# A change to a kernel

A Trainium2 kernel in raw Bass. Each change is traced through the code before it is run; then its result is given, and at the end why.

## The inputs

From the reference program:

~~~python
kernel_name = 'mk_conv_attn_hybrid_d4_conv_nhwc128_r4_1b296e'
~~~

The reference program's inputs, by name, type and shape:

~~~text
x: float32 [16, 56, 56, 32]
L0_conv_w_qkv: float32 [32, 384]
L0_conv_pos_emb: float32 [13, 13]
L0_conv_w_out: float32 [128, 32]
L0_conv_b_out: float32 [32]
L1_conv_router: float32 [64, 10, 32]
L1_conv_bo_time: float32 [32]
L1_conv_bo_send: float32 [32]
L1_conv_bo_recv: float32 [32]
L1_conv_g1: float32 [32]
L1_conv_be1: float32 [32]
L1_conv_g2: float32 [32]
L1_conv_be2: float32 [32]
L1_conv_g3: float32 [32]
L1_conv_be3: float32 [32]
L1_conv_g4: float32 [32]
L1_conv_be4: float32 [32]
L1_conv_W1a: float32 [32, 128]
L1_conv_b1a: float32 [128]
L1_conv_W2a: float32 [128, 32]
L1_conv_b2a: float32 [32]
L1_conv_W1b: float32 [32, 128]
L1_conv_b1b: float32 [128]
L1_conv_W2b: float32 [128, 32]
L1_conv_b2b: float32 [32]
L2_attn_W_Q: float32 [32, 32]
L2_attn_W_K: float32 [32, 32]
L2_attn_W_V: float32 [32, 32]
L2_ffn_gate_w: float32 [16, 32]
L2_ffn_gate_b: float32 [16]
L2_ffn_weight1: float32 [16, 33, 128]
L2_ffn_weight2: float32 [16, 129, 32]
L3_attn_Wq: float32 [32, 32]
L3_attn_Wk: float32 [32, 32]
L3_attn_Wv: float32 [32, 32]
L3_ffn_gate_w: float32 [16, 32]
L3_ffn_gate_b: float32 [16]
L3_ffn_weight1: float32 [16, 33, 128]
L3_ffn_weight2: float32 [16, 129, 32]
~~~

## The kernel

This version passes the check below. Parts that the changes do not touch are left out, as marked.

~~~python
from contextlib import ExitStack
import concourse.bass as bass
from concourse import mybir
from concourse.alu_op_type import AluOpType as ALU
class Shared:
    pass
F32, BF16, I32 = mybir.dt.float32, mybir.dt.bfloat16, mybir.dt.int32
ACT = mybir.ActivationFunctionType
AX = mybir.AxisListType
P = 128
C = 32
S = 56 * 56
NT = -(-S // P)
LAST = S - (NT - 1) * P
NEG = -1e30
def make_constants(nc, ctx):
    def sb(name, shape, dt):
        return ctx.enter_context(nc.sbuf_tensor(name, shape, dt))
    k = Shared()
    k.ident = sb("ident", [P, P], F32)
# ... lines 21 to 51 left out
    NB = m.NB
    QB = 512
# ... lines 54 to 57 left out
    RING, RE = 7, 21
    LEAD, LAG, BATCH = 28, 6, 12
    def rows(t):
        return P if t < LT else LAST
# ... lines 62 to 85 left out
        img, j, bank = SCORES[n]
        return bank[-1][0] >= QT * j
    BATCHES = []
    for img in range(NB):
# ... lines 90 to 94 left out
    NS, NM = len(SCORES), NB * sum(len(max_banks(j)) + 1 for j in range(NJ))
# ... lines 96 to 98 left out
    for img in range(NB):
# ... lines 100 to 112 left out
    for img in range(NB):
# ... lines 114 to 131 left out
    PLACE = {x: n for n, x in enumerate(BANKED)}
# ... lines 133 to 142 left out
        def sb(name, shape, dt=F32):
            return ctx.enter_context(nc.sbuf_tensor(f"{tag}_{name}", shape, dt))
        def pb(name, shape, dt=F32):
            return ctx.enter_context(nc.psum_tensor(f"{tag}_{name}", shape, dt))
        def sem(name):
            return ctx.enter_context(nc.semaphore(f"{tag}_{name}"))
# ... lines 149 to 152 left out
        MEAN, RSTD = sb("mean", [P, NT]), sb("rstd", [P, 2, NT])
# ... lines 154 to 159 left out
        NM_ = sb("nm", [P, 2, NJ, QT])
# ... lines 161 to 163 left out
        OT = sb("ot", [P, 2, QT, C])
# ... lines 165 to 168 left out
        R = [pb(f"r{i}", [P, QB]) for i in range(RING)]
        ACC = pb("acc", [P, QB])
        def bank_of(x):
            return R[PLACE[("mask", x[1]) if x[0] == "max" and x[1] in MASK_AT else x] % RING]
        w_in, w_mm, w_out = sem("w_in"), sem("w_mm"), sem("w_out")
        with nc.Block() as block:
            @block.sync
            def _(sp):
                sp.dma_start(WQ[:], wq).then_inc(w_in, 16)
                sp.dma_start(WK[:], wk).then_inc(w_in, 16)
                sp.dma_start(WV[:], wv).then_inc(w_in, 16)
            @block.tensor
            def _(pe):
                pe.wait_ge(w_in, 48)
                b = k.basis[:, 0:C]
                nc.tensor.matmul(ACC[0:C, 0:C], WQ[:], b, start=True, stop=True).then_inc(w_mm, 1)
                pe.wait_ge(w_out, 1)
                nc.tensor.matmul(ACC[0:C, 0:C], WK[:], b, start=True, stop=True).then_inc(w_mm, 1)
                pe.wait_ge(w_out, 2)
                nc.tensor.matmul(ACC[0:C, 0:C], WQB[:], WKB[:], start=True, stop=True).then_inc(w_mm, 1)
                pe.wait_ge(w_out, 3)
                nc.tensor.matmul(ACC[:, 0:C], k.basis[:], WV[:], start=True, stop=True).then_inc(w_mm, 1)
            @block.vector
            def _(dve):
                nc.vector.memset(EPS[:], eps)
                nc.vector.memset(V[:, :, :, 0:1], 1.0)
                nc.vector.memset(VR[:, :, :, 0:1], 1.0)
                nc.vector.memset(MX[:], -3.0e38)
                dve.wait_ge(w_mm, 1)
                nc.vector.tensor_copy(WQB[:], ACC[0:C, 0:C]).then_inc(w_out, 1)
                dve.wait_ge(w_mm, 2)
                nc.vector.tensor_copy(WKB[:], ACC[0:C, 0:C]).then_inc(w_out, 1)
                dve.wait_ge(w_mm, 3)
                nc.vector.tensor_scalar(A[:], ACC[0:C, None, 0:C].to_broadcast([C, QT, C]), float(C) ** -0.5, None,
                                        ALU.mult).then_inc(w_out, 1)
                dve.wait_ge(w_mm, 4)
                nc.vector.tensor_copy(WF[:, 0:C], ACC[:, 0:C]).then_inc(w_out, 1)
                for g in range(4):
                    nc.vector.tensor_copy(WF[g * C:(g + 1) * C, C:C + 1], k.ident[0:C, 0:1]).then_inc(w_out, 1)
                dve.wait_ge(w_out, 8)
                nc.vector.memset(O0[:], 0.0)
        vr_ready, v_ready = sem("vr_ready"), sem("v_ready")
        stat_step, var_ready, log_ready, root_ready = sem("stat_step"), sem("var_ready"), sem("log_ready"), sem("root_ready")
        s_full, exp_done, mask_done, pv_done = sem("s_full"), sem("exp_done"), sem("mask_done"), sem("pv_done")
        m_full, max_read, block_max, shift_in = sem("m_full"), sem("max_read"), sem("block_max"), sem("shift_in")
        item_full, item_copied, ot_ready = sem("item_full"), sem("item_copied"), sem("ot_ready")
# ... lines 215 to 217 left out
            def _(sp):
                for img in range(NB):
                    for j in range(NJ):
                        nq, r = q_tiles(j), rows(QT * j)
                        sp.wait_ge(block_max, img * NJ + j + 1)
                        for i in range(nq):
                            c = j * QB + i * P
                            for g0 in (0, C):
                                sp.dma_start(QT_[g0:g0 + 1, img % 2, c:c + r], NM_[P - r:P, img % 2, j, i:i + 1],
                                             allow_slow_non_contiguous=True).then_inc(shift_in, 16)
                        sp.wait_ge(shift_in, shifts(img, j))
# ... lines 229 to 231 left out
                def step(ins):
                    steps[0] += 1
                    ins.then_inc(stat_step, 1)
                    pool.wait_ge(stat_step, steps[0])
# ... lines 236 to 303 left out
                def bank_free(x):
                    if PLACE[x] < RING:
                        return
                    old = BANKED[PLACE[x] - RING]
                    if old[0] == "score":
                        pe.wait_ge(exp_done, old[1] + 1)
                    elif old[0] in ("max", "mask"):
                        pe.wait_ge(max_read, old[1] + 1)
                    elif old[0] == "final":
                        pe.wait_ge(ot_ready, FINAL[old] + 1)
                    else:
                        pe.wait_ge(item_copied, COPIED[old] + 1)
# ... lines 316 to 516 left out
    for _ in range(3):
# ... lines 518 to 522 left out
def token_mlps(nc, m, k, w, eps, tag):
    QD = 4
    NQ = m.NB // QD
    QB, TB = 512, 4
    NF = -(-NT // TB)
    W = NT * QD
    WIDE = [P, W, C]
    def rows(t):
        return P if t < NT - 1 else LAST
    def span(f):
        return QB * f, min(QB * (f + 1), S)
    STEPS = [(q, i, f) for i in range(2) for q in range(NQ) for f in range(NF)]
    NG = len(STEPS)
# ... lines 536 to 546 left out
    with ExitStack() as ctx:
        def sb(name, shape, dt=F32):
            return ctx.enter_context(nc.sbuf_tensor(f"{tag}_{name}", shape, dt))
        def pb(name, shape, dt=F32):
            return ctx.enter_context(nc.psum_tensor(f"{tag}_{name}", shape, dt))
        def sem(name):
            return ctx.enter_context(nc.semaphore(f"{tag}_{name}"))
        X = [sb(f"x{q}", [P, NT, QD, C]) for q in range(NQ)]
        SQ = [sb(f"sq{i}", [P, NT, QD, C]) for i in range(2)]
        MEAN, VAR, RT, TM = [sb(n, [P, W]) for n in ("mean", "var", "rt", "tm")]
        RX, RU, RZ = 3, 2, 2
        XT = [sb(f"xT{i}", [P, QB]) for i in range(RX)]
        HS = [sb(f"hs{i}", [P, QB]) for i in range(2 * QD)]
        Z = [sb(f"z{i}", [P, QB]) for i in range(RZ)]
        W1 = [sb(f"w1{n}", [P, HID]) for n in "ab"]
        W2 = [sb(f"w2{n}", [HID, C]) for n in "ab"]
# ... lines 563 to 567 left out
        BB = [sb(f"bb{n}", [P, 1]) for n in "ab"]
        B2 = [sb(f"b2{n}", [P, 1]) for n in "ab"]
# ... lines 570 to 573 left out
        U = [pb(f"u{i}", [P, QB]) for i in range(RU)]
        OB = pb("ob", [P, QB])
        LOADS = 2 * (4 * QD + 3) + len(ROW) - 1
        time_in, w_in, w_mm, w_step, w_ready = [sem(n) for n in ("time_in", "w_in", "w_mm", "w_step", "w_ready")]
        added, centred, scaled = sem("added"), sem("centred"), sem("scaled")
        squared, squared_act, sq_read, vec = sem("squared"), sem("squared_act"), sem("sq_read"), sem("vec")
        affine, grown, stored = sem("affine"), sem("grown"), sem("stored")
        tr_full, tr_read = sem("tr_full"), sem("tr_read")
        h_full, gelu_done = sem("h_full"), sem("gelu_done")
        u_full, z_done = sem("u_full"), sem("z_done")
        ob_full, x_done = sem("ob_full"), sem("x_done")
        def results(q, i):
            return (i * NQ + q + 1) * NF
        def images(q):
            return m.T[:, q * QD:(q + 1) * QD].rearrange("p b t c -> p t b c")
        with nc.Block() as block:
# ... lines 590 to 649 left out
            def _(dve):
                steps, wsteps = [0], [0]
                def step(ins):
                    steps[0] += 1
                    ins.then_inc(vec, 1)
                    dve.wait_ge(vec, steps[0])
# ... lines 656 to 663 left out
                def weights():
# ... lines 665 to 676 left out
                    for i in range(2):
                        ins = nc.vector.tensor_copy(BB[i][:], U[i][:, 1:2])
# ... lines 679 to 718 left out
            def _(pe):
# ... lines 720 to 737 left out
                def hidden(g):
                    q, i, f = STEPS[g]
                    lo, hi = span(f)
# ... lines 741 to 747 left out
                def second(g):
                    q, i, f = STEPS[g]
                    lo, hi = span(f)
                    bank = U[g % RU]
# ... lines 752 to 759 left out
                def flip_back(g):
# ... lines 761 to 764 left out
                    for t in range(TB * f, min(TB * f + TB, NT)):
                        c0, r = (t % TB) * P, rows(t)
# ... lines 767 to 779 left out
            def _(act):
# ... lines 781 to 783 left out
                def take_flip(g):
                    lo, hi = span(STEPS[g][2])
                    act.wait_ge(tr_full, g + 1)
                    nc.scalar.copy(XT[g % RX][:, 0:hi - lo], TR[:, 0:hi - lo]).then_inc(tr_read, 1)
                def take_hidden(g, b):
                    q, i, f = STEPS[g]
                    lo, hi = span(f)
# ... lines 791 to 793 left out
                def take_z(g):
                    q, i, f = STEPS[g]
                    lo, hi = span(f)
# ... lines 797 to 799 left out
                def take_out(g):
                    q, i, f = STEPS[g]
                    act.wait_ge(ob_full, g + 1)
                    if f < NF - 1:
                        ins = nc.scalar.copy(X[q][:, TB * f:TB * f + TB].rearrange("p t b c -> p (t b c)"), OB[:])
                    else:
                        ins = nc.scalar.copy(X[q][0:LAST, NT - 1].rearrange("p b c -> p (b c)"), OB[0:LAST, 0:P])
# ... lines 807 to 825 left out
IMG = 56
# ... lines 827 to 829 left out
K = WS * WS
SLOT = 64
HEADS = 4
def window_attention(nc, m, k, wqkvT, pos, w_out, b_out, eps, tag, load):
    NB = m.NB
    HK = HEADS * K
# ... lines 836 to 838 left out
    NF = -(-NT // 4)
    NBK = -(-NT // 16)
    SQ_, SK_ = 4, 3
    HALF = HK * 2
    def rows(t):
        return P if t < NT - 1 else LAST
    with ExitStack() as ctx:
        def sb(name, shape, dt=F32):
            return ctx.enter_context(nc.sbuf_tensor(f"{tag}_{name}", shape, dt))
        def pb(name, shape, dt=F32):
            return ctx.enter_context(nc.psum_tensor(f"{tag}_{name}", shape, dt))
        def sem(name):
            return ctx.enter_context(nc.semaphore(f"{tag}_{name}"))
# ... lines 852 to 855 left out
        XR = sb("xr", [C, S])
        OT = sb("ot", [2 * C, S])
        PT = sb("pt", [P, 2, 2 * HALF])
# ... lines 859 to 866 left out
        VE, RS, TM, SH = [sb(x, [C, 1]) for x in ("ve", "rs", "tm", "sh")]
# ... lines 868 to 879 left out
        w_in, pos_in, w_mm, w_st, w_pl = sem("w_in"), sem("pos_in"), sem("w_mm"), sem("w_st"), sem("w_pl")
# ... lines 881 to 884 left out
        mx_full, nmx_done, max_done = sem("mx_full"), sem("nmx_done"), sem("max_done")
        exq_done, sum_done, ln_done, shift_done = sem("exq_done"), sem("sum_done"), sem("ln_done"), sem("shift_done")
        shift_in = sem("shift_in")
        s_full, exp_done, pv_done = sem("s_full"), sem("exp_done"), sem("pv_done")
# ... lines 889 to 892 left out
        for img in range(1, NB):
# ... lines 894 to 920 left out
        with nc.Block() as block:
            @block.tensor
            def _(pe):
                def flip(img, f):
# ... lines 925 to 929 left out
                    for t in range(4 * f, min(4 * f + 4, NT)):
                        c0 = (t % 4) * P
# ... lines 932 to 944 left out
                def pairs(banks, n, buf, slot):
                    for p in range(NW // 2):
                        bank = banks[p // 2]
                        c0 = (p % 2) * HK
# ... lines 949 to 954 left out
                def maxima(n):
                    pe.wait_ge(mk_ready, n + 1)
                    pe.wait_ge(mk_half, n + 1)
                    if n:
                        pe.wait_ge(max_done, n)
                    for last in pairs(MXB, n, MK, k_slot(n)):
                        pass
                    last.then_inc(mx_full, 1)
# ... lines 963 to 968 left out
                def weigh(n):
# ... lines 970 to 972 left out
                    for pp in range(NW // 4):
                        c0 = pp * K
# ... lines 975 to 982 left out
                def back(img, f):
                    pe.wait_ge(dp_read, DP_AT[("back", img, f)])
                    g0 = img % 2 * C
                    for t in range(16 * f, min(16 * f + 16, NT)):
                        c0, r = (t % 16) * C, rows(t)
# ... lines 988 to 1044 left out
            def _(act):
                def take_flip(img, f):
                    lo, hi = 512 * f, min(512 * f + 512, S)
# ... lines 1048 to 1105 left out
            def _(dve):
# ... lines 1107 to 1127 left out
                def take_sum(n):
                    dve.wait_ge(exq_done, n + 1)
                    nc.vector.tensor_reduce(LS[:], EXQ[:].rearrange("p (a c) -> p a c", c=K), AX.X,
                                            ALU.add).then_inc(sum_done, 1)
                def take_log(n):
                    dve.wait_ge(ln_done, n + 1)
                    nc.vector.tensor_tensor(NMX[:, n % 2, :], NMX[:, n % 2, :], LN[:],
                                            ALU.subtract).then_inc(shift_done, 1)
                def take_flip(n):
                    dve.wait_ge(dp_full, DP_AT[("nm", n)] + 1)
# ... lines 1138 to 1140 left out
                def stats(img):
                    base = img * STATS
                    steps = [0]
                    def step(ins):
                        steps[0] += 1
                        ins.then_inc(stat_step, 1)
                        dve.wait_ge(stat_step, base + steps[0])
                    dve.wait_ge(bn_done, (img + 1) * NF)
# ... lines 1149 to 1152 left out
                    nc.vector.tensor_scalar(SH[:], TM[:], -1.0, None, ALU.mult).then_inc(stat_done, 1)
                    dve.wait_ge(stat_done, img + 1)
                def bn(img, f):
                    lo, hi = 512 * f, min(512 * f + 512, S)
                    dve.wait_ge(yp_read, YP_AT[("flip", img, f)] + 1)
                    nc.vector.bn_stats(BN[:, f, :], XR[:, lo:hi]).then_inc(bn_done, 1)
# ... lines 1159 to 1183 left out
                def out_rows(img, f):
                    lo, hi = 16 * f, min(16 * f + 16, NT)
# ... lines 1186 to 1191 left out
                    nc.vector.tensor_tensor(t, t, DP[:, 0:(full - lo) * C], ALU.add).then_inc(dp_read, 1)
                done = [0]
                def setup(ins):
                    done[0] += 1
                    ins.then_inc(w_st, 1)
# ... lines 1197 to 1259 left out
            def _(pool):
                def windows(img):
                    for i in range(NW):
                        y0 = WS * i + DISP
                        parts = [(0, WS, y0)] if i < NW - 1 else [(0, WS - DISP, y0), (WS - DISP, DISP, 0)]
                        for r0, nr, y in parts:
                            src = XR[:, y * IMG:(y + nr) * IMG].rearrange("c (y x) -> c y x", x=IMG)
                            for j0, nj, c0, ncol, x in ((0, NW - 1, 0, WS, DISP),
                                                        (NW - 1, 1, 0, WS - DISP, IMG - WS + DISP),
                                                        (NW - 1, 1, WS - DISP, DISP, 0)):
                                dst = XW[0:C, img % 2, i * NW + j0:i * NW + j0 + nj, 0:K]\
                                    .rearrange("c j (y x) -> c y j x", x=WS)[:, r0:r0 + nr, :, c0:c0 + ncol]
                                if nj > 1:
                                    s = src[:, :, x:x + nj * WS].rearrange("c y (j x) -> c y j x", x=WS)
                                else:
                                    s = src[:, :, None, x:x + ncol]
                                last = nc.gpsimd.tensor_scalar(dst, s, RS[:], SH[:], ALU.mult, ALU.add)
                    last.then_inc(xw_ready, 1)
                done = [0]
                def setup(ins):
                    done[0] += 1
                    ins.then_inc(w_pl, 1)
                    pool.wait_ge(w_pl, done[0])
                def fetch(img):
                    pool.wait_ge(loaded[min(img, 3)], 32 if img < 3 else 32 * (NB - 3))
                    nc.gpsimd.tensor_copy(XC[:], m.T[:, img]).then_inc(xc_ready, 1)
                def ones(par):
                    setup(nc.gpsimd.memset(XW[ONE:ONE + 1, par, :, 0:K], 1.0))
                    idn = XW[BIAS:BIAS + K, par, :, 0:K]
                    setup(nc.gpsimd.affine_select(out=idn, in_=idn, compare_op=ALU.not_equal, fill=1.0, base=0,
                                                  pattern=[[0, NW * NW], [-1, K]], channel_multiplier=1))
# ... lines 1291 to 1293 left out
                for i, v in enumerate((lambda t: t[:, :, 4:7], lambda t: t[:, 4:7, :])):
# ... lines 1295 to 1306 left out
                for img in range(NB):
# ... lines 1308 to 1310 left out
                    windows(img)
            @block.sync
            def _(sp):
                load(sp, 0, loaded[0])
                for i, t in enumerate((WQT, WKT, WVT)):
                    sp.dma_start(t[:], wqkvT[i * P:(i + 1) * P, :].rearrange("(h d) c -> d h c", d=C)).then_inc(w_in, 16)
                sp.dma_start(WO[:], w_out.rearrange("(h d) c -> d h c", d=C)).then_inc(w_in, 16)
                sp.dma_start(BO[:], b_out[:, None]).then_inc(w_in, 16)
                for q in range(K):
                    a, b = WS - 1 - q // WS, WS - 1 - q % WS
                    sp.dma_start(MSK[BIAS + q:BIAS + q + 1, 0, :].rearrange("p (a b) -> p a b", a=WS),
                                 pos[None, a:a + WS, b:b + WS]).then_inc(pos_in, 16)
                load(sp, 1, loaded[1])
                load(sp, 2, loaded[2])
                for n in range(N):
                    if n + 3 < NB:
                        load(sp, n + 3, loaded[3])
                    sp.wait_ge(dp_read, DP_AT[("nm", n)] + 1)
                    if n:
                        sp.wait_ge(shift_in, 32 * n)
                    for half in range(2):
                        sp.dma_start(MQ[ONE:ONE + 1, q_slot(n), half].rearrange("o p h c -> o (p h) c"),
                                     NMT[:, n % 2, half * SLOT:half * SLOT + K]).then_inc(shift_in, 16)
                sp.wait_ge(shift_in, 32 * N)
E_ = 16
TOPK = 8
TAKEN = -3.0e38
def expert_choice(nc, m, k, gate_wT, gate_b, weight1, weight2, tag):
# ... lines 1339 to 1353 stand in the diff
        def pb(name, shape, dt=F32):
# ... lines 1355 to 1364 stand in the diff
        W1 = sb("w1", [C + 1, E_, HID])
# ... lines 1366 to 1582 stand in the diff
    with nc.Block() as block:
        @block.gpsimd
        def _(pool):
            nc.gpsimd.memset(m.T[:, m.NB], 0.0).then_inc(cleared, 1)
            pool.wait_ge(cleared, 1)
            nc.gpsimd.memset(m.T[LAST:P, :, NT - 1], 0.0).then_inc(cleared, 1)
            pool.wait_ge(cleared, 2)
def load_image(m, x, sp, i, loaded):
    sp.dma_start(m.T[:, i, 0:NT - 1, :],
                 x[i, 0:(NT - 1) * P, :].rearrange("(t p) c -> p t c", p=P)).then_inc(loaded, 16)
    sp.dma_start(m.T[0:LAST, i, NT - 1, :], x[i, (NT - 1) * P:S, :]).then_inc(loaded, 16)
def store_images(nc, m, out):
    stored = m.sem("T_stored")
    with nc.Block() as block:
        @block.sync
        def _(sp):
            for i in range(m.NB):
                sp.dma_start(out[i, 0:(NT - 1) * P, :].rearrange("(t p) c -> p t c", p=P),
                             m.T[:, i, 0:NT - 1, :]).then_inc(stored, 16)
                sp.dma_start(out[i, (NT - 1) * P:S, :], m.T[0:LAST, i, NT - 1, :]).then_inc(stored, 16)
            sp.wait_ge(stored, 32 * m.NB)
def program(nc, a, out):
    with ExitStack() as ctx:
        k = make_constants(nc, ctx)
        m = Shared()
        m.NB = NB
        m.sem = lambda name: ctx.enter_context(nc.semaphore(name))
        m.T = ctx.enter_context(nc.sbuf_tensor("T", [P, NB + 1, NT, C], F32))
        m.mean = ctx.enter_context(nc.sbuf_tensor("mean", [P, NB + 1, NT], F32))
        m.rstd = ctx.enter_context(nc.sbuf_tensor("rstd", [P, NB + 1, NT], F32))
# ... lines 1613 to 1616 left out
        for layer, wq, wk, wv in (("L2", "W_Q", "W_K", "W_V"), ("L3", "Wq", "Wk", "Wv")):
            causal_attention(nc, m, k, *(a[f"{layer}_attn_{w}"] for w in (wq, wk, wv)), 1e-5, f"{layer}a")
            expert_choice(nc, m, k, *(a[f"{layer}_ffn_{w}"] for w in ("gate_w", "gate_b", "weight1", "weight2")),
# ... lines 1620 to 1623 left out
def kernel(**inputs):
# ... lines 1625 to 1630 left out
    for name, value in inputs.items():
# ... lines 1632 to 1634 left out
        if name in TRANSPOSED:
            v = v.T
        if name == "x":
            v = v.reshape(NB, S, C)
        v = _np.ascontiguousarray(v)
        arrays[f"in_{name}"] = v
        args[name] = nc.dram_tensor(f"in_{name}", v.shape, _mybir.dt.from_np(v.dtype), kind="ExternalInput").ap()
    out = nc.dram_tensor("out_0", (NB, S, C), F32, kind="ExternalOutput").ap()
    program(nc, args, out)
    r = _run(nc, [arrays], core_ids=[0])
    return r.results[0]["out_0"].reshape(NB, IMG, IMG, C)
~~~

## The check

Each version is built for the chip and then run in the instruction-level simulator with its race detector on. The run must end, and the outputs must be finite and agree with the reference within bounds. A version can fail by a data race, a semaphore race, a deadlock, NaN or inf, wrong values, a read of memory that it has not written, or a refusal by the build. The simulator fills memory that was never written with NaN and refuses most reads of bytes that still belong to an earlier tile.

## Change 1, to the kernel above

~~~diff
--- before.py
+++ after.py
@@ -1339,15 +1339,31 @@
     QD = 4
     NH = 2
     NI = QD * NH
-    NO = m.NB // NI
+    NG = m.NB // NI
     QB = 512
-    CH = -(-S // QB)
     TB = QB // P
-    NB4 = -(-NT // TB)
+    NF = -(-NT // TB)
+    HALVES = [(0, 3 * TB), (3 * TB, NT)]
     def rows(t):
         return P if t < NT - 1 else LAST
     def span(f):
         return QB * f, min(QB * (f + 1), S)
+    def tiles(f):
+        return range(TB * f, min(TB * f + TB, NT))
+    FILLS = []
+    for g in range(NG):
+        for f in range(NF + 1):
+            if f < NF:
+                FILLS += [("xT", g, 0, f), ("xT", g, 1, f)]
+            if f:
+                FILLS += [("lg", g, 0, f - 1)]
+    for g in range(NG):
+        FILLS += [("wT", g, 0, f) for f in range(NF)]
+    for g in range(NG):
+        FILLS += [("out", g, h, f) for f in range(NF) for h in range(NH)]
+    PLACE = {x: n for n, x in enumerate(FILLS)}
+    BY_ACT = {x: n for n, x in enumerate(x for x in FILLS if x[0] != "out")}
+    BY_DVE = {x: n for n, x in enumerate(x for x in FILLS if x[0] == "out")}
     with ExitStack() as ctx:
         def sb(name, shape, dt=F32):
             return ctx.enter_context(nc.sbuf_tensor(f"{tag}_{name}", shape, dt))
@@ -1355,10 +1371,11 @@
             return ctx.enter_context(nc.psum_tensor(f"{tag}_{name}", shape, dt))
         def sem(name):
             return ctx.enter_context(nc.semaphore(f"{tag}_{name}"))
-        XN = sb("xn", [P, NT, NI, C])
-        XT = sb("xT", [P, S])
-        LG = sb("lg", [P, S])
-        EX = sb("ex", [P, S])
+        RX = 2
+        XN = [sb(f"xn{g}", [P, NT, NI, C]) for g in range(NG)]
+        XT = [[sb(f"xT{h}{i}", [P, QB]) for i in range(RX)] for h in range(NH)]
+        LG = [sb(f"lg{g}", [P, S]) for g in range(NG)]
+        EX = [sb(f"ex{g}", [P, S]) for g in range(NG)]
         WT = sb("wT", [P, NT, P])
         GW = sb("gw", [P, QD * E_])
         GB = sb("gb", [P, 1])
@@ -1366,217 +1383,262 @@
         W2 = sb("w2", [HID, E_, C])
         B2 = sb("b2", [C, E_])
         SAME = sb("same", [P, QD, C])
-        M8 = sb("m8", [P, TOPK])
-        NM = sb("nm", [P, 1])
-        SUM = sb("sum", [P, 1])
-        RS = sb("rs", [P, 1])
+        M8 = [sb(f"m8{g}", [P, TOPK]) for g in range(NG)]
+        NM, SUM, RS = [[sb(f"{n}{g}", [P, 1]) for g in range(NG)] for n in ("nm", "sum", "rs")]
         PM = sb("pm", [P, QD, C])
-        PL = sb("pl", [P, C])
-        PN = sb("pn", [P, C])
+        PL, PN, OB = [sb(n, [P, C]) for n in ("pl", "pn", "ob")]
         PT = sb("pT", [C + 1, E_, NI])
         HT = sb("hT", [HID, E_ * NI])
         OT = sb("oT", [C, NI, E_])
-        OB = sb("ob", [P, C])
         OK = sb("ok", [P, QD, C])
         RING = 4
         R = [pb(f"r{i}", [P, QB]) for i in range(RING)]
-        PP = pb("pp", [P, QD * C])
-        SM = [pb(f"sm{i}", [P, P]) for i in range(3)]
-        w_in, w_set = sem("w_in"), sem("w_set")
+        PP = pb("pp", [P, NG, QD * C])
+        SM = [pb(f"sm{i}", [P, NG, P]) for i in range(3)]
+        def bank_of(x):
+            return R[PLACE[x] % RING]
+        set_done, same_step = sem("set_done"), sem("same_step")
+        gate_in, bias_in, w_in = sem("gate_in"), sem("bias_in"), sem("w_in")
+        norm_step, vec = sem("norm_step"), sem("vec")
+        ring_full, act_read, dve_read = sem("ring_full"), sem("act_read"), sem("dve_read")
+        max_done, exp_done, picked = sem("max_done"), sem("exp_done"), sem("picked")
+        pooled, mean_ready, turned, pt_ready = sem("pooled"), sem("mean_ready"), sem("turned"), sem("pt_ready")
+        hidden, gelu_done, second, ot_ready = sem("hidden"), sem("gelu_done"), sem("second"), sem("ot_ready")
+        ot_turned, ok_ready = sem("ot_turned"), sem("ok_ready")
         with nc.Block() as block:
-            @block.vector
-            def _(dve):
-                nc.vector.memset(GW[:], 0.0).then_inc(w_set, 1)
-                nc.vector.memset(PT[:], 1.0).then_inc(w_set, 1)
-                dve.wait_ge(w_set, 2)
             @block.gpsimd
             def _(pool):
-                s1, s2 = sem("s1"), sem("s2")
-                nc.gpsimd.memset(SAME[:], 1.0).then_inc(s1, 1)
-                pool.wait_ge(s1, 1)
+                nc.gpsimd.memset(SAME[:], 1.0).then_inc(same_step, 1)
                 n = 1
                 for h in range(NH):
                     part = SAME[h * 64:(h + 1) * 64]
                     for sign, base in ((1, 0), (-1, E_ - 1)):
+                        pool.wait_ge(same_step, n)
                         nc.gpsimd.affine_select(out=part, in_=part, compare_op=ALU.is_ge, fill=0.0, base=base,
                                                 pattern=[[-sign * E_, QD], [0, C]],
-                                                channel_multiplier=sign).then_inc(s1, 1)
+                                                channel_multiplier=sign).then_inc(same_step, 1)
                         n += 1
-                        pool.wait_ge(s1, n)
             @block.sync
             def _(sp):
-                sp.wait_ge(w_set, 1)
+                sp.wait_ge(set_done, 1)
                 for b in range(QD):
-                    sp.dma_start(GW[b * C:(b + 1) * C, b * E_:(b + 1) * E_], gate_wT).then_inc(w_in, 16)
+                    sp.dma_start(GW[b * C:(b + 1) * C, b * E_:(b + 1) * E_], gate_wT).then_inc(gate_in, 16)
                 for b in range(NI):
-                    sp.dma_start(GB[b * E_:(b + 1) * E_, :], gate_b[:, None]).then_inc(w_in, 16)
+                    sp.dma_start(GB[b * E_:(b + 1) * E_, :], gate_b[:, None]).then_inc(bias_in, 16)
                 sp.dma_start(W1[:], weight1.rearrange("e d h -> d e h")).then_inc(w_in, 16)
                 sp.dma_start(W2[:], weight2[:, 0:HID, :].rearrange("e h o -> h e o")).then_inc(w_in, 16)
                 sp.dma_start(B2[:], weight2[:, HID, :].rearrange("e o -> o e"), allow_slow_non_contiguous=True).then_inc(w_in, 16)
-                sp.wait_ge(w_in, 16 * (QD + NI + 3))
-        norm_step = sem("norm_step")
-        ring_full, ring_read_a, ring_read_v = sem("ring_full"), sem("ring_read_a"), sem("ring_read_v")
-        vec, exp_done = sem("vec"), sem("exp_done")
-        pooled_done, small_full, gelu_done = sem("pooled_done"), sem("small_full"), sem("gelu_done")
-        FILLS = [(x, h, f) for h in range(NH) for x in ("xT", "lg") for f in range(NB4)]
-        FILLS += [("wT", 0, f) for f in range(NB4)]
-        N_A = len(FILLS)
-        FILLS += [("out", h, f) for h in range(NH) for f in range(NB4)]
-        N_V = len(FILLS) - N_A
-        N_ALL = N_A + N_V
-        VEC = 13
-        with nc.Fori(0, NO) as o:
-            with nc.Block() as block:
-                @block.tensor
-                def _(pe):
-                    def free(n):
-                        if n >= RING:
-                            prev = n - RING
-                            if prev < N_A:
-                                pe.wait_ge(ring_read_a, o * N_A + prev + 1)
-                            else:
-                                pe.wait_ge(ring_read_v, o * N_V + prev - N_A + 1)
-                    for n, (x, h, f) in enumerate(FILLS):
-                        free(n)
-                        pe.nop(nofuse=True)
-                        bank = R[n % RING]
-                        lo, hi = span(f)
-                        if x == "xT":
-                            if f == 0:
-                                pe.wait_ge(norm_step, o * NH * 2 + 2 * h + 2)
-                            for t in range(TB * f, min(TB * f + TB, NT)):
+                sp.wait_ge(w_in, 48)
+            @block.vector
+            def _(dve):
+                norms, vecs = [0], [0]
+                def step(ins):
+                    vecs[0] += 1
+                    ins.then_inc(vec, 1)
+                    dve.wait_ge(vec, vecs[0])
+                def normalise(g, part):
+                    a, b = HALVES[part]
+                    img = slice(g * NI, (g + 1) * NI)
+                    shape = [P, b - a, NI, C]
+                    x = XN[g][:, a:b]
+                    for src, stat, op in ((m.T[:, img, a:b].rearrange("p b t c -> p t b c"), m.mean, ALU.subtract),
+                                          (x, m.rstd, ALU.mult)):
+                        nc.vector.tensor_tensor(
+                            x, src, stat[:, img, a:b].rearrange("p b t -> p t b")[:, :, :, None].to_broadcast(shape),
+                            op).then_inc(norm_step, 1)
+                        norms[0] += 1
+                        dve.wait_ge(norm_step, norms[0])
+                def maxima(g):
+                    dve.wait_ge(act_read, BY_ACT[("lg", g, 0, NF - 1)] + 1)
+                    step(nc.vector.max(M8[g][:], LG[g][:]))
+                    nc.vector.tensor_scalar(NM[g][:], M8[g][:, 0:1], -1.0, None, ALU.mult).then_inc(max_done, 1)
+                def pick(g):
+                    dve.wait_ge(exp_done, g + 1)
+                    step(nc.vector.match_replace(LG[g][:], M8[g][:], LG[g][:], TAKEN))
+                    nc.vector.scalar_tensor_tensor(out=EX[g][:], in0=LG[g][:], scalar=TAKEN, in1=EX[g][:],
+                                                   op0=ALU.is_equal, op1=ALU.mult).then_inc(picked, 1)
+                    step(nc.vector.reciprocal(RS[g][:], SUM[g][:]))
+                def take_pooled(g):
+                    dve.wait_ge(pooled, g + 1)
+                    step(nc.vector.tensor_tensor(PM[:], PP[:, g].rearrange("p (b c) -> p b c", b=QD), SAME[:], ALU.mult))
+                    step(nc.vector.tensor_reduce(PL[:], PM[:].rearrange("p b c -> p c b"), AX.X, ALU.add))
+                    nc.vector.tensor_scalar(PN[:], PL[:], RS[g][:], None, ALU.mult).then_inc(mean_ready, 1)
+                def take_turned(g):
+                    dve.wait_ge(turned, g + 1)
+                    nc.vector.tensor_copy(PT[0:C].rearrange("c e b -> c b e"),
+                                          SM[0][0:C, g, :].rearrange("c (b e) -> c b e", e=E_)).then_inc(pt_ready, 1)
+                def take_second(g):
+                    dve.wait_ge(second, g + 1)
+                    nc.vector.tensor_tensor(OT[:].rearrange("o b e -> o e b"),
+                                            SM[2][0:C, g, :].rearrange("o (e b) -> o e b", b=NI),
+                                            B2[:][:, :, None].to_broadcast([C, E_, NI]), ALU.add).then_inc(ot_ready, 1)
+                    dve.wait_ge(ot_turned, g + 1)
+                    step(nc.vector.tensor_scalar(OB[:], SM[0][:, g, 0:C], RS[g][:], None, ALU.mult))
+                    nc.vector.tensor_tensor(OK[:], SAME[:], OB[:][:, None, :].to_broadcast([P, QD, C]),
+                                            ALU.mult).then_inc(ok_ready, 1)
+                def results(g):
+                    for f in range(NF):
+                        for h in range(NH):
+                            x = ("out", g, h, f)
+                            r, nt = (P, TB) if f < NF - 1 else (LAST, 1)
+                            img = slice(g * NI + h * QD, g * NI + (h + 1) * QD)
+                            dve.wait_ge(ring_full, PLACE[x] + 1)
+                            t = m.T[0:r, img, TB * f:TB * f + nt, :].rearrange("p b t c -> p t b c")
+                            nc.vector.tensor_tensor(
+                                t, t, bank_of(x)[0:r, 0:nt * P].rearrange("p (t b c) -> p t b c", t=nt, b=QD),
+                                ALU.add).then_inc(dve_read, 1)
+                nc.vector.memset(GW[:], 0.0).then_inc(set_done, 1)
+                nc.vector.memset(PT[:], 1.0).then_inc(set_done, 1)
+                dve.wait_ge(set_done, 2)
+                normalise(0, 0)
+                normalise(0, 1)
+                normalise(1, 0)
+                maxima(0)
+                normalise(1, 1)
+                pick(0)
+                maxima(1)
+                pick(1)
+                dve.wait_ge(same_step, 5)
+                dve.wait_ge(w_in, 48)
+                take_pooled(0)
+                take_turned(0)
+                take_pooled(1)
+                take_second(0)
+                take_turned(1)
+                results(0)
+                take_second(1)
+                results(1)
+                dve.wait_ge(dve_read, len(BY_DVE))
+            @block.tensor
+            def _(pe):
+                def bank_free(x):
+                    n = PLACE[x]
+                    if n >= RING:
+                        old = FILLS[n - RING]
+                        if old in BY_ACT:
+                            pe.wait_ge(act_read, BY_ACT[old] + 1)
+                        else:
+                            pe.wait_ge(dve_read, BY_DVE[old] + 1)
+                def front(g):
+                    for x in FILLS:
+                        if x[0] == "xT" and x[1] == g:
+                            _, _, h, f = x
+                            bank_free(x)
+                            pe.wait_ge(norm_step, 2 * (2 * g + (1 if tiles(f)[0] >= HALVES[1][0] else 0)) + 2)
+                            for t in tiles(f):
                                 c0, r = (t % TB) * P, rows(t)
-                                last = nc.tensor.transpose(bank[:, c0:c0 + r],
-                                                           XN[0:r, t, QD * h:QD * (h + 1)].rearrange("p b c -> p (b c)"),
+                                last = nc.tensor.transpose(bank_of(x)[:, c0:c0 + r],
+                                                           XN[g][0:r, t, QD * h:QD * (h + 1)].rearrange("p b c -> p (b c)"),
                                                            k.ident[0:r, 0:r])
-                        elif x == "lg":
-                            pe.wait_ge(ring_read_a, o * N_A + FILLS.index(("xT", h, f)) + 1)
-                            pe.nop(nofuse=True)
-                            last = nc.tensor.matmul(bank[64 * h:64 * h + 64, 0:hi - lo], GW[:], XT[:, lo:hi],
-                                                    start=True, stop=True)
-                        elif x == "wT":
-                            if f == 0:
-                                pe.wait_ge(vec, o * VEC + 4)
-                                pe.nop(nofuse=True)
-                            for t in range(TB * f, min(TB * f + TB, NT)):
-                                c0, r = (t % TB) * P, rows(t)
-                                last = nc.tensor.transpose(bank[0:r, c0:c0 + P], EX[:, t * P:t * P + r], k.ident[:])
+                            last.then_inc(ring_full, 1)
+                        elif x[0] == "lg" and x[1] == g:
+                            f = x[3]
+                            lo, hi = span(f)
+                            bank_free(x)
+                            pe.wait_ge(gate_in, 16 * QD)
+                            for h in range(NH):
+                                pe.wait_ge(act_read, BY_ACT[("xT", g, h, f)] + 1)
+                                last = nc.tensor.matmul(bank_of(x)[64 * h:64 * h + 64, 0:hi - lo], GW[:],
+                                                        XT[h][f % RX][:, 0:hi - lo], start=True, stop=True)
+                            last.then_inc(ring_full, 1)
+                def turn_weights(g):
+                    pe.wait_ge(picked, g + 1)
+                    for f in range(NF):
+                        x = ("wT", g, 0, f)
+                        bank_free(x)
+                        for t in tiles(f):
+                            c0, r = (t % TB) * P, rows(t)
+                            last = nc.tensor.transpose(bank_of(x)[0:r, c0:c0 + P], EX[g][:, t * P:t * P + r], k.ident[:])
+                        last.then_inc(ring_full, 1)
+                def pool_tokens(g):
+                    for f in range(NF):
+                        pe.wait_ge(act_read, BY_ACT[("wT", g, 0, f)] + 1)
+                        for t in tiles(f):
+                            r = rows(t)
+                            for h in range(NH):
+                                last = nc.tensor.matmul(PP[64 * h:64 * h + 64, g], WT[0:r, t, 64 * h:64 * h + 64],
+                                                        XN[g][0:r, t, QD * h:QD * (h + 1)].rearrange("p b c -> p (b c)"),
+                                                        start=(t == 0), stop=(t == NT - 1))
+                    last.then_inc(pooled, 1)
+                def first_layer(g):
+                    pe.wait_ge(mean_ready, g + 1)
+                    nc.tensor.transpose(SM[0][0:C, g], PN[:], k.ident[:]).then_inc(turned, 1)
+                    pe.wait_ge(w_in, 48)
+                    pe.wait_ge(pt_ready, g + 1)
+                    for e in range(E_):
+                        last = nc.tensor.matmul(SM[1][:, g, e * NI:(e + 1) * NI], W1[:, e, :], PT[:, e, :],
+                                                start=True, stop=True)
+                    last.then_inc(hidden, 1)
+                def second_layer(g):
+                    pe.wait_ge(gelu_done, g + 1)
+                    for e in range(E_):
+                        last = nc.tensor.matmul(SM[2][0:C, g, e * NI:(e + 1) * NI], W2[:, e, :],
+                                                HT[:, e * NI:(e + 1) * NI], start=True, stop=True)
+                    last.then_inc(second, 1)
+                    pe.wait_ge(ot_ready, g + 1)
+                    nc.tensor.transpose(SM[0][:, g, 0:C], OT[:].rearrange("o b e -> o (b e)"),
+                                        k.ident[0:C, 0:C]).then_inc(ot_turned, 1)
+                def out(g):
+                    pe.wait_ge(ok_ready, g + 1)
+                    for f in range(NF):
+                        pair = [("out", g, h, f) for h in range(NH)]
+                        for x in pair:
+                            bank_free(x)
+                        for t in tiles(f):
+                            c0, r = (t % TB) * P, rows(t)
+                            for h, x in enumerate(pair):
+                                ins = nc.tensor.matmul(bank_of(x)[0:r, c0:c0 + P],
+                                                       EX[g][64 * h:64 * h + 64, t * P:t * P + r],
+                                                       OK[64 * h:64 * h + 64].rearrange("p b c -> p (b c)"),
+                                                       start=True, stop=True)
+                                if t == tiles(f)[-1]:
+                                    ins.then_inc(ring_full, 1)
+                front(0)
+                front(1)
+                turn_weights(0)
+                pool_tokens(0)
+                turn_weights(1)
+                first_layer(0)
+                pool_tokens(1)
+                second_layer(0)
+                first_layer(1)
+                out(0)
+                second_layer(1)
+                out(1)
+            @block.scalar
+            def _(act):
+                def exponential(g):
+                    act.wait_ge(max_done, g + 1)
+                    nc.scalar.activation(EX[g][:], LG[g][:], ACT.Exp, bias=NM[g][:],
+                                         accum_out=SUM[g][:]).then_inc(exp_done, 1)
+                def gelu(g):
+                    act.wait_ge(hidden, g + 1)
+                    nc.scalar.activation(HT[:], SM[1][:, g, :], ACT.Gelu).then_inc(gelu_done, 1)
+                for x in FILLS:
+                    kind, g, h, f = x
+                    lo, hi = span(f)
+                    if kind == "out":
+                        break
+                    act.wait_ge(ring_full, PLACE[x] + 1)
+                    if kind == "xT":
+                        ins = nc.scalar.copy(XT[h][f % RX][:, 0:hi - lo], bank_of(x)[:, 0:hi - lo])
+                    elif kind == "lg":
+                        act.wait_ge(bias_in, 16 * NI)
+                        ins = nc.scalar.activation(LG[g][:, lo:hi], bank_of(x)[:, 0:hi - lo], ACT.Identity, bias=GB[:])
+                    else:
+                        if g:
+                            act.wait_ge(pooled, g)
+                        if f == NF - 1:
+                            ins = nc.scalar.copy(WT[0:LAST, NT - 1, :], bank_of(x)[0:LAST, 0:P])
                         else:
-                            if n == N_A:
-                                pe.wait_ge(ring_read_a, o * N_A + N_A)
-                                for hh in range(NH):
-                                    for t in range(NT):
-                                        r = rows(t)
-                                        s = nc.tensor.matmul(PP[64 * hh:64 * hh + 64, :],
-                                                             WT[0:r, t, 64 * hh:64 * hh + 64],
-                                                             XN[0:r, t, QD * hh:QD * (hh + 1)].rearrange("p b c -> p (b c)"),
-                                                             start=(t == 0), stop=(t == NT - 1))
-                                s.then_inc(pooled_done, 1)
-                                pe.wait_ge(vec, o * VEC + 9)
-                                nc.tensor.transpose(SM[0][0:C, :], PN[:], k.ident[:]).then_inc(small_full, 1)
-                                pe.wait_ge(vec, o * VEC + 10)
-                                for e in range(E_):
-                                    s = nc.tensor.matmul(SM[1][:, e * NI:(e + 1) * NI], W1[:, e, :], PT[:, e, :],
-                                                         start=True, stop=True)
-                                s.then_inc(small_full, 1)
-                                pe.wait_ge(gelu_done, o + 1)
-                                for e in range(E_):
-                                    s = nc.tensor.matmul(SM[2][0:C, e * NI:(e + 1) * NI], W2[:, e, :],
-                                                         HT[:, e * NI:(e + 1) * NI], start=True, stop=True)
-                                s.then_inc(small_full, 1)
-                                pe.wait_ge(vec, o * VEC + 11)
-                                pe.nop(nofuse=True)
-                                nc.tensor.transpose(SM[0][:, 0:C], OT[:].rearrange("o b e -> o (b e)"),
-                                                    k.ident[0:C, 0:C]).then_inc(small_full, 1)
-                                pe.wait_ge(vec, o * VEC + 13)
-                            for t in range(TB * f, min(TB * f + TB, NT)):
-                                c0, r = (t % TB) * P, rows(t)
-                                last = nc.tensor.matmul(bank[0:r, c0:c0 + P],
-                                                        EX[64 * h:64 * h + 64, t * P:t * P + r],
-                                                        OK[64 * h:64 * h + 64].rearrange("p b c -> p (b c)"),
-                                                        start=True, stop=True)
-                        last.then_inc(ring_full, 1)
-                @block.scalar
-                def _(act):
-                    for n in range(N_A):
-                        x, h, f = FILLS[n]
-                        bank = R[n % RING]
-                        lo, hi = span(f)
-                        act.wait_ge(ring_full, o * N_ALL + n + 1)
-                        if x == "xT":
-                            if h and f == 0:
-                                pass
-                            ins = nc.scalar.copy(XT[:, lo:hi], bank[:, 0:hi - lo])
-                        elif x == "lg":
-                            ins = nc.scalar.activation(LG[64 * h:64 * h + 64, lo:hi], bank[64 * h:64 * h + 64, 0:hi - lo],
-                                                       ACT.Identity, bias=GB[64 * h:64 * h + 64, :])
-                        else:
-                            if f == NB4 - 1:
-                                ins = nc.scalar.copy(WT[0:LAST, NT - 1, :], bank[0:LAST, 0:P])
-                            else:
-                                ins = nc.scalar.copy(WT[:, TB * f:TB * f + TB, :].rearrange("p t e -> p (t e)"), bank[:])
-                        ins.then_inc(ring_read_a, 1)
-                        if n == NH * 2 * NB4 - 1:
-                            act.wait_ge(vec, o * VEC + 2)
-                            nc.scalar.activation(EX[:], LG[:], ACT.Exp, bias=NM[:],
-                                                 accum_out=SUM[:]).then_inc(exp_done, 1)
-                    act.wait_ge(small_full, o * 4 + 2)
-                    nc.scalar.activation(HT[:], SM[1][:], ACT.Gelu).then_inc(gelu_done, 1)
-                @block.vector
-                def _(dve):
-                    for h in range(NH):
-                        img = bass.ds(o * NI + h * QD, QD)
-                        xn = XN[:, :, QD * h:QD * (h + 1), :]
-                        shape = [P, NT, QD, C]
-                        nc.vector.tensor_tensor(
-                            xn, m.T[:, img].rearrange("p b t c -> p t b c"),
-                            m.mean[:, img].rearrange("p b t -> p t b")[:, :, :, None].to_broadcast(shape),
-                            ALU.subtract).then_inc(norm_step, 1)
-                        dve.wait_ge(norm_step, o * NH * 2 + 2 * h + 1)
-                        nc.vector.tensor_tensor(
-                            xn, xn, m.rstd[:, img].rearrange("p b t -> p t b")[:, :, :, None].to_broadcast(shape),
-                            ALU.mult).then_inc(norm_step, 1)
-                    n = [0]
-                    def step(ins):
-                        n[0] += 1
-                        ins.then_inc(vec, 1)
-                        dve.wait_ge(vec, o * VEC + n[0])
-                    dve.wait_ge(ring_read_a, o * N_A + NH * 2 * NB4)
-                    dve.nop(nofuse=True)
-                    step(nc.vector.max(M8[:], LG[:]))
-                    step(nc.vector.tensor_scalar(NM[:], M8[:, 0:1], -1.0, None, ALU.mult))
-                    dve.wait_ge(exp_done, o + 1)
-                    dve.nop(nofuse=True)
-                    step(nc.vector.match_replace(LG[:], M8[:], LG[:], TAKEN))
-                    step(nc.vector.scalar_tensor_tensor(out=EX[:], in0=LG[:], scalar=TAKEN, in1=EX[:],
-                                                        op0=ALU.is_equal, op1=ALU.mult))
-                    step(nc.vector.reciprocal(RS[:], SUM[:]))
-                    dve.wait_ge(pooled_done, o + 1)
-                    step(nc.vector.tensor_tensor(PM[:], PP[:].rearrange("p (b c) -> p b c", b=QD), SAME[:], ALU.mult))
-                    step(nc.vector.tensor_reduce(PL[:], PM[:].rearrange("p b c -> p c b"), AX.X, ALU.add))
-                    step(nc.vector.tensor_scalar(PN[:], PL[:], RS[:], None, ALU.mult))
-                    step(nc.vector.tensor_copy(NM[:], RS[:]))
-                    dve.wait_ge(small_full, o * 4 + 1)
-                    step(nc.vector.tensor_copy(PT[0:C].rearrange("c e b -> c b e"),
-                                               SM[0][0:C, :].rearrange("c (b e) -> c b e", e=E_)))
-                    dve.wait_ge(small_full, o * 4 + 3)
-                    step(nc.vector.tensor_tensor(OT[:].rearrange("o b e -> o e b"),
-                                                 SM[2][0:C, :].rearrange("o (e b) -> o e b", b=NI),
-                                                 B2[:][:, :, None].to_broadcast([C, E_, NI]), ALU.add))
-                    dve.wait_ge(small_full, o * 4 + 4)
-                    step(nc.vector.tensor_scalar(OB[:], SM[0][:, 0:C], RS[:], None, ALU.mult))
-                    step(nc.vector.tensor_tensor(OK[:], SAME[:], OB[:][:, None, :].to_broadcast([P, QD, C]), ALU.mult))
-                    assert n[0] == VEC
-                    for i in range(N_V):
-                        x, h, f = FILLS[N_A + i]
-                        bank = R[(N_A + i) % RING]
-                        r, nt = (P, TB) if f < NB4 - 1 else (LAST, 1)
-                        dve.wait_ge(ring_full, o * N_ALL + N_A + i + 1)
-                        t = m.T[0:r, bass.ds(o * NI + h * QD, QD), TB * f:TB * f + nt, :].rearrange("p b t c -> p t b c")
-                        nc.vector.tensor_tensor(t, t, bank[0:r, 0:nt * P].rearrange("p (t b c) -> p t b c", t=nt, b=QD),
-                                                ALU.add).then_inc(ring_read_v, 1)
-                    dve.wait_ge(ring_read_v, o * N_V + N_V)
-                    dve.nop(nofuse=True)
+                            ins = nc.scalar.copy(WT[:, TB * f:TB * f + TB, :].rearrange("p t e -> p (t e)"), bank_of(x)[:])
+                    ins.then_inc(act_read, 1)
+                    if x == ("lg", 1, 0, 1):
+                        exponential(0)
+                    if x == ("wT", 0, 0, NF - 1):
+                        exponential(1)
+                gelu(0)
+                gelu(1)
 NB = 16
 def clear_padding(nc, m):
     cleared = m.sem("T_cleared")
~~~

### Trace

1. The diff, hunk by hunk.
- Hunk 1: `NO` becomes `NG` = 16 // 8 = 2; `NF` = 7 (NT = 25, LAST = 64); `HALVES` = (0,12), (12,25); new `FILLS`, `PLACE`, `BY_ACT`, `BY_DVE`.
- Hunk 2: `XN`, `LG`, `EX` per group; `XT` becomes four [P, 512] tiles, a ring of 2 per h.
- Hunk 3: `M8`, `NM`, `SUM`, `RS` per group; `PP` [P,2,128] and `SM` [P,2,128] hold both groups; new semaphores; the weight block and the `Fori` loop merge into one block with both groups interleaved.

2. Index tables. Group 0: xT f0 at 0,1; xT f1 at 2,3; lg0 at 4; xT f2 at 5,6; lg1 at 7; xT f6 at 17,18; lg5 at 19; lg6 at 20. Group 1 takes 21..41, with lg(1,1) at 28. wT group 0 is 42..48, wT group 1 is 49..55, out group 0 is 56..69, out group 1 is 70..83. `BY_ACT` equals `PLACE` up to 55. PE issues the fills in this order, so `ring_full` counts match `PLACE`.

3. SBUF space per partition. `T` 17·25·32·4 = 54400; `mean`, `rstd` 3400; `XN` 51200; `XT` 8192; `LG`, `EX` 50176; `WT` 12800. `SM[1][:, ...]` against `W1[:, e, :]` gives HID = 128, so `W1` 8192, `W2` 2048; small tiles about 4000. The total is near 195000 bytes against about 208 KiB = 212992, with the constants partly left out. PSUM: 4 + 1 + 3 tensors, at most 8 banks.

4. `XT` ring. The copy of xT f2 (index 5) overwrites `XT[0][0]`, which lg0 (index 4) reads. ACT first waits `ring_full` ≥ 6, and the increment for lg0 is on its last matmul, so the read is complete. Across groups, index 21 overwrites slot 0, read by lg6 (20): `ring_full` ≥ 22 covers it.

5. Normalisation. `norm_step` reaches 2, 4, 6, 8 after (0,0), (0,1), (1,0), (1,1). PE waits 2 for f = 0..2 (tiles up to 11) and 4 for f ≥ 3 in group 0, then 6 and 8 in group 1. The boundary at tile 12 is exact. The two lg matmuls write partitions 0-63 and 64-127 from full-row operands, different quadrants, after `gate_in` ≥ 64.

6. Deadlock in the front? `maxima(0)` needs `act_read` ≥ 21, which needs `norm_step` 4. `exponential(0)` follows index 28 = lg(1,1), which needs xT f2 of group 1, `norm_step` 6, already issued before `maxima(0)`. `pick(0)` follows `normalise(1,1)`. `exponential(1)` follows index 48 and needs `maxima(1)`, which needs `act_read` ≥ 42. `turn_weights(1)` waits `picked` ≥ 2, given by `pick(1)`. ACT at index 49 waits `pooled` ≥ 1, issued earlier on PE. `first_layer(0)` follows `turn_weights(1)`, whose `bank_free` waits need only ACT copies. `gelu(0)` follows index 55 and `hidden` 1. No cycle forms.

7. `PP` shared by both groups. It is 1024 bytes per partition, one bank. `take_pooled(0)` reads `PP[:, 0]` inside a `step`, before `mean_ready` 1. PE's `first_layer(0)` waits `mean_ready` ≥ 1, and `pool_tokens(1)` comes after it, so its `start=True` and writes follow the read. `take_pooled(1)` waits `pooled` ≥ 2.

8. `SM` banks. `SM[0]`: transpose (`turned` 1), DVE read (`pt_ready` 1), transpose in `second_layer(0)` after the `pt_ready` wait, DVE read into `OB` after `ot_turned` 1. Does `first_layer(1)` write `SM[0][0:C, 1]` while DVE reads `SM[0][:, 0, 0:C]`? PE order: `second_layer(0)` ends with the transpose that raises `ot_turned` to 1. Next is `pe.wait_ge(mean_ready, 2)`. DVE raised that in `take_pooled(1)`, before `take_second(0)`, so the wait is already met. PE issues `transpose(SM[0][0:C, g], PN[:], ...)` at once, while DVE, released by `ot_turned` ≥ 1, runs `tensor_scalar(OB[:], SM[0][:, g, 0:C], ...)`. `SM[0]` is 1024 bytes per partition, one bank; the write covers partitions 0-31, the read all 128. The bytes differ (columns 128..255 against 0..31), the bank and quadrant 0 are the same. The Trainium skill, PSUM — Partial Sum Buffer, states that two engines on one bank × quadrant collide even on disjoint columns. No semaphore orders the pair: `ok_ready` 1 is waited only in `out(0)`, after `first_layer(1)`. This is an unordered bank conflict.

9. `SM[1]`, `SM[2]`, `PT`, `HT`. `first_layer(1)` writes `SM[1]` after PE waited `gelu_done` ≥ 1. `take_turned(1)` rewrites `PT` after `turned` 2, which follows the group 0 matmuls. `gelu(1)` rewrites `HT` after `hidden` 2, later than `second` 1. `second_layer(1)` writes `SM[2]` after `ot_ready` 1, and its `SM[0]` transpose follows `ot_ready` 2. These close.

10. `OK` reuse. `take_second(1)` rewrites `OK` after `ot_turned` 2, which follows `out(0)` on PE. `PN` rewrite in `take_pooled(1)` follows `turned` 1.

11. `out(g)`. Matmuls for h = 0 and h = 1 use row tiles 0-63 and 64-127 but write different banks (56 and 57 mod 4). With different row tiles of successive f: index 58 (h = 0) uses bank 2, and h always keeps parity, so banks 0 and 2 serve h = 0 only. `bank_free` for 56..59 waits on ACT, later on `dve_read`.

12. Same-engine DVE pairs. In `pick`, the `scalar_tensor_tensor` carries `picked` and DVE never waits on it; it reads `LG[g]` and writes `EX[g]`, which DVE does not touch again. `NM[g]` is read only by ACT after `max_done`. `RS[g]` is stepped. `PN`, `OT`, `OK` are rewritten on DVE only after PE waits on their increments. `results` reads and writes `m.T` after `norm_step` waits; each call touches distinct tiles. `SAME` is read after `same_step` ≥ 5, `B2` after `w_in` ≥ 48.

13. Semaphores. `sp.wait_ge(set_done, 1)` with two memsets incrementing `set_done`: the same shape was `w_set`; the Trainium skill, PSUM — Partial Sum Buffer, gives the VectorE queue as strict FIFO, so the first increment belongs to the `GW` memset, with small residual doubt. `gate_in` 64, `bias_in` 128, `w_in` 48 are full totals.

14. Weighing. No space fault, deadlock or unwritten read was found. The one open fault is step 8: PE's write of `SM[0][0:C, 1]` and DVE's read of `SM[0][:, 0, 0:C]` are both released by the same `ot_turned` transpose, share a bank and quadrant, and have no ordering on any schedule. The `set_done` doubt is weaker. The version would pass only if the detector tracks bytes and not banks. The forecast is a PSUM bank conflict reported as a data race.

Verdict before the run: it fails with a data race (chance of passing: 22 in 100).

### Result

The version failed with a data race.

~~~text
PsumBankConflict: PSUM bank conflict (core 0): DVE READ(L2f_sm0) and the earlier PE WRITE(L2f_sm0) both use PSUM bank 5, partitions 0-31, and nothing orders them: the earlier instruction is PE instruction #13899 and engine DVE is only synchronized with PE instructions through #13898.
Prior Instruction I-42154 :  PE Matmult wait:S[L2f_mean_ready]>=2 out=[dt.float32@L2f_sm0_set+128:[[256, 32], [1, 128]]] in=[dt.float32@ident_set:[[128, 128], [1, 128]], dt.float32@L2f_pn_set:[[32, 128], [1, 32]]] start_tensor_calc=True stop_tensor_calc=True is_transpose=True tile_size=(128, 32) tile_position=(0, 0)  update:S[L2f_turned]++1
Current Instruction I-41628 : DVE TensorScalarPtr wait:S[L2f_ot_turned]>=1 out=[dt.float32@L2f_ob_set:[[32, 128], [1, 32]]] in=[dt.float32@L2f_sm0_set:[[256, 128], [1, 32]], dt.float32@L2f_rs0_set:[[1, 128], [1, 1]]] op0=AluOpType.mult reverse0=False op1=AluOpType.bypass reverse1=False apply_transpose=False is_tensor_scalar_addr=False is_scalar_tensor_tensor=False is_tensor_tensor_scan=False negate_second_output=False  update:S[L2f_vec]++1
~~~

## Trying a fix

Step 8 found this. PE #13899 is the `SM[0][0:C, g]` transpose for `g` = 1, behind `L2f_mean_ready` ≥ 2; the DVE read behind `L2f_ot_turned` ≥ 1 fills `OB`. Both use bank 5, partitions 0-31. PE must wait for `ok_ready`, which follows that read.

~~~diff
--- before.py
+++ after.py
@@ -1563,4 +1563,6 @@
                 def first_layer(g):
                     pe.wait_ge(mean_ready, g + 1)
+                    if g:
+                        pe.wait_ge(ok_ready, g)
                     nc.tensor.transpose(SM[0][0:C, g], PN[:], k.ident[:]).then_inc(turned, 1)
                     pe.wait_ge(w_in, 48)
~~~

The `OB` read is followed by a `vec` wait before the `OK` multiply raises `ok_ready`, so the new wait orders the read before the group 1 transpose. The risk is a cycle, but `take_second(0)` needs only `second` 1 and `ot_turned` 1, both issued earlier on PE, and it precedes `take_turned(1)` on DVE. The other uses of `SM` and `PP` appear ordered by `pt_ready`, `gelu_done`, `ot_ready` and `mean_ready`. A pass is likely. Chance of passing: 90 in 100.

The patched version passed the check.

The run confirms that ordering the `OB` read before the group 1 transpose removes the conflict; the patched version was not run on a chip. The patch cures the fault and gives up the overlap of that transpose with the `OB` and `OK` instructions. "PE must wait for `ok_ready`" is too strong: `vec` ≥ 11, the count of the `OB` step, would order the pair too.

## Why change 1 failed

The rule that decides the case is in the Trainium skill, PSUM — Partial Sum Buffer: two engines on one bank × quadrant collide even on disjoint columns. The earlier kernel handled one group per loop trip. After the transpose of `OT`, `SM[0]` was not written again until the next trip, and TensorE had first waited `vec` ≥ `o * VEC + 13`. A chip would be harmed too whenever the two overlap: that page gives status 1004 and mostly wrong data for the colliding reader (not run).

The trace in hindsight. Step 8 decided it. Step 14 is loose in "both released by the same `ot_turned` transpose": only the VectorE read waits on `ot_turned`; the TensorE write waits on `mean_ready` ≥ 2 and follows that transpose in queue order. The result settles that the detector tracks banks. The patched version keeps `sp.wait_ge(set_done, 1)`, so the doubt of step 13 is no fault for the check, and the conclusion of step 3 that the tensors fit held. Step 3 rested on left-out lines for the constants and inferred HID; step 13 leaned partly on "the same shape was `w_set`".

To carry over. When a change packs several groups into one PSUM bank and interleaves them, check every two accesses by different engines to the same bank and quadrant, reads and writes alike; here they were a TensorE write for group g+1 and a VectorE read for group g. Disjoint columns do not separate them; a semaphore that orders one after the other does, and so does another bank or quadrant.
